# A change to a kernel

A Trainium2 kernel in raw Bass. Each change is traced through the code before it is run; then its result is given, and at the end why.

## The inputs

From the reference program:

~~~python
kernel_name = 'mk_sandwich_d1_jaxref_r8_52352d'
_drawn_inputs = setup_inputs
def setup_inputs(seed: int=0):
    np.random.seed(seed)
    _w = jnp.asarray
    def _L0_attn_setup():
        import jax, jax.numpy as jnp
        import numpy as np
        import math
        B, T, E = (2, 256, 256)
        G, QPG, D = (4, 4, 128)
        def sinusoidal_pe(t, d, dtype):
            pos = jnp.arange(t, dtype=jnp.float32)[:, None]
            i = jnp.arange(0, d, 2, dtype=jnp.float32)
            inv_freq = jnp.exp(-(jnp.log(10000.0) * i / d))
            ang = pos * inv_freq
            pe = jnp.zeros((t, d), dtype=jnp.float32)
            pe = pe.at[:, 0::2].set(jnp.sin(ang)).at[:, 1::2].set(jnp.cos(ang))
            return pe.astype(dtype)
        key = jax.random.key(seed)
        ks = jax.random.split(key, 6)
        s = lambda fan_in: 1.0 / math.sqrt(fan_in)
        return {'x': jax.random.normal(ks[0], (B, T, E), dtype=jnp.float32), 'wq': jax.random.uniform(ks[1], (E, G * QPG * D), jnp.float32, -s(E), s(E)), 'bq': jax.random.uniform(ks[2], (G * QPG * D,), jnp.float32, -s(E), s(E)), 'wkv': jax.random.uniform(ks[3], (E, 2 * G * D), jnp.float32, -s(E), s(E)), 'bkv': jax.random.uniform(ks[4], (2 * G * D,), jnp.float32, -s(E), s(E)), 'wo': jax.random.uniform(ks[5], (G * QPG * D, E), jnp.float32, -s(G * QPG * D), s(G * QPG * D))}
    _L0_attn_in = _L0_attn_setup()
    def _L0_ffn_setup():
        import jax, jax.numpy as jnp
        import numpy as np
        H = 256
        F = 176
        E = 64
        TOP_K = 6
        CAP = 64
        SCALE = 1.0
        F_SH = 2 * F
        B, S = (1, 256)
        key = jax.random.key(seed)
        ks = jax.random.split(key, 8)
        s = 0.02
        return {'hidden_states': jax.random.normal(ks[0], (B, S, H), jnp.float32), 'gate_w': jax.random.normal(ks[1], (E, H), jnp.float32) * s, 'w_gate': jax.random.normal(ks[2], (E, H, F), jnp.float32) * s, 'w_up': jax.random.normal(ks[3], (E, H, F), jnp.float32) * s, 'w_down': jax.random.normal(ks[4], (E, F, H), jnp.float32) * s, 'sh_gate': jax.random.normal(ks[5], (F_SH, H), jnp.float32) * s, 'sh_up': jax.random.normal(ks[6], (F_SH, H), jnp.float32) * s, 'sh_down': jax.random.normal(ks[7], (H, F_SH), jnp.float32) * s}
    _L0_ffn_in = _L0_ffn_setup()
    _d = {'L0_attn_x': _L0_attn_in['x'], 'L0_attn_wq': _L0_attn_in['wq'], 'L0_attn_bq': _L0_attn_in['bq'], 'L0_attn_wkv': _L0_attn_in['wkv'], 'L0_attn_bkv': _L0_attn_in['bkv'], 'L0_attn_wo': _L0_attn_in['wo'], 'L0_ffn_gate_w': _L0_ffn_in['gate_w'], 'L0_ffn_w_gate': _L0_ffn_in['w_gate'], 'L0_ffn_w_up': _L0_ffn_in['w_up'], 'L0_ffn_w_down': _L0_ffn_in['w_down'], 'L0_ffn_sh_gate': _L0_ffn_in['sh_gate'], 'L0_ffn_sh_up': _L0_ffn_in['sh_up'], 'L0_ffn_sh_down': _L0_ffn_in['sh_down']}
    _x0 = _d['L0_attn_x']
    _d['L0_attn_x'] = jax.random.normal(jax.random.fold_in(jax.random.key(seed), 1), (8, 512, 256), dtype=_x0.dtype)
    del _x0
    return _d
def setup_inputs(seed=0):
    import zlib
    import numpy as np
    out = dict(_drawn_inputs(seed))
    spreads = {}
    factors = {'L0_attn_bq': 2.822,
     'L0_ffn_gate_w': 3.506,
     'L0_ffn_w_gate': 2.861,
     'L0_ffn_w_up': 2.748,
     'L0_ffn_w_down': 2.758}
    for name, (base, spread) in spreads.items():
        noise = np.random.default_rng([zlib.crc32(name.encode()), seed]).standard_normal(out[name].shape)
        drawn = base * np.exp(spread * noise) if base else spread * noise
        out[name] = jnp.asarray(drawn.astype(out[name].dtype))
    for name, factor in factors.items():
        out[name] = (out[name] * factor).astype(out[name].dtype)
    return out
~~~

## The kernel

This version passes the check below. Parts that the changes do not touch are left out, as marked.

~~~python
from contextlib import ExitStack
import concourse.bass as bass
from concourse import mybir
F32 = mybir.dt.float32
F32R = mybir.dt.float32r
BF16 = mybir.dt.bfloat16
I32 = mybir.dt.int32
U32 = mybir.dt.uint32
ALU = mybir.AluOpType
ACT = mybir.ActivationFunctionType
AX = mybir.AxisListType.X
P = 128
TOP_K = 6
CAP = 64
# ... lines 15 to 17 left out
class Chan:
    def __init__(self, bank, full, taken):
        self.bank, self.full, self.taken = bank, full, taken
def build(nc, x, wq, bqT, wkv, bkvT, wo, gwT, w_in, w_out, sgT, suT, sdT, consts, out):
    NB, T, E = x.shape
    NQ = wq.shape[1] // P
    NG = wkv.shape[1] // (2 * P)
# ... lines 25 to 27 left out
    NE, F = 2 * w_in.shape[0], w_in.shape[4] // 2
    FS = sgT.shape[1]
    NT = NB * T
    FCH = [(f, min(P, FS - f)) for f in range(0, FS, P)]
    NF = len(FCH)
    HT = T // 2
# ... lines 34 to 37 left out
    SUMROWS = NT + TRASH
    S4 = float(P) ** -0.25
    N = NB * NQ
    NP = NE // 2
    LAST = NB - 1
    assert T == 512 and E == 256 and F % 2 == 0 and NE == 64 and NQ == 16 and NG == 4 and NF == 3
    table = nc.dram_tensor("token_table", [NT + 1, ROW], F32, kind="Internal").ap()
    x2_dram = nc.dram_tensor("x2_rows", [NT, E], F32, kind="Internal").ap()
# ... lines 46 to 49 left out
    table_rows = table[0:NT, :].rearrange("(b i p) e -> b p i e", p=P, i=TT)
    ffn_rows = sums[0:NT, :].rearrange("(b i p) e -> b p i e", p=P, i=TT)
    x2_runs = x2_dram.rearrange("(b p i) e -> b p i e", p=P, i=TT)
    sum_runs = [sums[a * SUMROWS:a * SUMROWS + NT, :].rearrange("(b p i) e -> b p i e", p=P, i=TT)
                for a in range(2)]
    out_runs = out.rearrange("b (p i) e -> b p i e", p=P)
    with ExitStack() as ctx:
        def sem(name):
            return ctx.enter_context(nc.semaphore(name))
# ... lines 59 to 61 left out
        def place(name, shape, dt):
            size = 4 if dt in (F32, F32R, I32, U32) else 2
            for n in shape[1:]:
                size *= n
            t = nc.alloc_sbuf_tensor_at(name, shape, dt, offset=at[0])
            at[0] += (size + 31) // 32 * 32
            return t
        weights_at = at[0]
        wq_h, wq_l = (place(f"wq_{s}", [P, EC, NQ * P], F32R) for s in "hl")
        wkv_h, wkv_l = (place(f"wkv_{s}", [P, EC, 2 * NG * P], F32R) for s in "hl")
        wkv_end = at[0]
        wo_h, wo_l = (place(f"wo_{s}", [P, NQ, E], F32R) for s in "hl")
        weights_end = at[0]
        sg_h, sg_l = (place(f"sg_{s}", [P, EC, FS], F32R) for s in "hl")
        su_h, su_l = (place(f"su_{s}", [P, EC, FS], F32R) for s in "hl")
        sd_h, sd_l = (place(f"sd_{s}", [P, NF, E], F32R) for s in "hl")
        gw = place("gw", [P, EC, 2, NE], F32R)
        ident = place("ident", [P, P], F32)
# ... lines 80 to 85 stand in the diff
        work_at = at[0]
        xn_h, xn_l = (place(f"xn_{s}", [P, EC, T], F32R) for s in "hl")
        k_both = place("k_both", [P, 2, 2, T], F32R)
        k_h, k_l = (k_both[:, s] for s in range(2))
        v_h, v_l = (place(f"v_{s}", [P, TT, NG * P], F32R) for s in "hl")
        heads_at = at[0]
        q_sum = place("q_sum", [P, T], F32)
        q_h, q_l = (place(f"q_{s}", [P, 2, T], F32R) for s in "hl")
        tri = [P * (i * (i + 1) // 2) for i in range(TT + 1)]
        prob = place("prob", [P, 2, tri[TT]], F32)
        PLACES = (3, 3, 2, 2)
        inv2 = [P * sum(PLACES[k] * (TT - k) for k in range(j)) for j in range(TT + 1)]
# ... lines 98 to 122 left out
        keys = place("keys", [P, CAP + T], F32)
# ... lines 124 to 128 left out
        zero_f = keys[:, CAP:CAP + ROW]
# ... lines 130 to 155 left out
        firsts = [place("firsts0", [P, NP // 2, CAP], F32)]
        assert at[0] <= weights_end
        at[0] = heads_end
        firsts.append(place("firsts1", [P, NP // 2, CAP], F32))
        assert at[0] <= stage_at
        at[0] = stage_at
        NX, ND = 8, 4
        dsum = [place(f"dsum{i}", [P, E], F32) for i in range(ND)]
        at[0] = stage_at
        gate_s, up_s = ([place(f"{n}{k}", [P, HT], F32) for k in range(2)] for n in ("gate_s", "up_s"))
        GATHERS_CLEAR = 4
        at[0] = tail_at + NX * ROW * 4 - 4 * HT * 4
        assert at[0] >= tail_at + GATHERS_CLEAR * ROW * 4
        sig_p, act_p = ([place(f"{n}{k}", [P, HT], F32) for k in range(2)] for n in ("sig_p", "act_p"))
        at[0] = tail_at
        xg = [place(f"xg{i}", [P, ROW], F32) for i in range(NX)]
        xt = [place(f"xt{i}", [P, EC, P], F32) for i in range(2)]
        logit_b = nc.alloc_sbuf_tensor_at("logit_b", [P, 2, NE + 2], F32, offset=at[0] - 2 * EC * P * 4)
# ... lines 174 to 182 stand in the diff
        idx_g = place("idx_g", [P, NP], I32)
        idx_s = place("idx_s", [P, NP], I32)
        after_experts = at[0]
        x2b_h, x2b_l = (place(f"x2b_{s}", [P, EC, HT], F32R) for s in "hl")
        ab_h, ab_l = (place(f"ab_{s}", [P, NF, HT], F32R) for s in "hl")
        sig_b = place("sig_b", [P, HT], F32)
        gated_b = place("act_b", [P, HT], F32)
        sig_t = place("sig_t", [P, HT], F32)
        gated_t = place("act_t", [P, HT], F32)
        mirror = place("mirror", [P, CAP], F32)
        list_t = place("list_t", [P, NE], F32)
        assert at[0] <= heads_end, (at[0], heads_end)
# ... lines 195 to 207 left out
        bank = {n: ctx.enter_context(nc.psum_tensor(f"bank_{n}", [P, 512], F32))
# ... lines 209 to 211 left out
        dma_const, dma_zero, dma_x = sem("dma_const"), sem("dma_zero"), sem("dma_x")
        dma_ident, dma_bias, dma_pe = sem("dma_ident"), sem("dma_bias"), sem("dma_pe")
        dma_wq = sem("dma_wq")
        dma_stage = [sem(f"dma_stage{i}") for i in range(3)]
        dma_x2, dma_rows, dma_x2in = sem("dma_x2"), sem("dma_rows"), sem("dma_x2in")
        dma_ffn = [sem(f"dma_ffn{k}") for k in range(2)]
        dma_firsts, dma_firsts_in = sem("dma_firsts"), sem("dma_firsts_in")
        dma_w = [sem(f"dma_w{s}") for s in range(NW)]
        dma_g = [sem(f"dma_g{i}") for i in range(NX)]
        dma_s, dma_out = [sem(f"dma_s{i}") for i in range(2)], sem("dma_out")
        dma_f = [sem(f"dma_f{b}") for b in range(NB)]
        zero_made = sem("zero_made")
        consts_made = sem("consts_made")
        split_high, split_low, rest_low = sem("split_high"), sem("split_low"), sem("rest_low")
        rest_made = sem("rest_made")
        exp_made, row_inv, prob_made = (sem(n) for n in ("exp_made", "row_inv", "prob_made"))
        pt_high, values_in = (sem(n) for n in ("pt_high", "values_in"))
        o_high, o_low, out_in, y0_out, y1_out = (
            sem(n) for n in ("o_high", "o_low", "out_in", "y0_out", "y1_out"))
        pos_high, pos_low = sem("pos_high"), sem("pos_low")
        xn_high, v_high, x2_high = sem("xn_high"), sem("v_high"), sem("x2_high")
        var_made, inv_made = sem("var_made"), sem("inv_made")
        x_normed, y_normed, x2_made, x2_normed = (
            sem(n) for n in ("x_normed", "y_normed", "x2_made", "x2_normed"))
        top_made, mask_made, router_exp, weights_made = (
            sem(n) for n in ("top_made", "mask_made", "router_exp", "weights_made"))
        tanh_raw = sem("tanh_raw")
        lists_made, dma_mirror = sem("lists_made"), sem("dma_mirror")
        tanh_made, gate_made, a_high, a_low = ([sem(f"{n}{k}") for k in range(2)]
                                               for n in ("tanh_made", "gate_made", "a_high", "a_low"))
# ... lines 242 to 247 stand in the diff
        same_made, target_made, second_made, same_in = (
            sem(f"e_{n}") for n in ("same_made", "target_made", "second_made", "same_in"))
        sum_dve, stats_made, bias_made, final_normed, final_made = (
            sem(n) for n in ("sum_dve", "stats_made", "bias_made", "final_normed", "final_made"))
        vec_step, pool_step = sem("vec_step"), sem("pool_step")
        ring = [Chan(bank[n], sem(f"{n}_full"), sem(f"{n}_taken")) for n in RING]
        BESIDE = {
            (0, 1): ("v", 0, 0), (1, 0): ("v", 0, 1), (3, 1): ("k", 1), (4, 2): ("v", 1, 0), (5, 2): ("v", 1, 1),
            (6, 1): ("x2t", 0), (6, 2): ("rt", 0), (7, 1): ("k", 2), (7, 2): ("mt", 0), (8, 0): ("gu", 0, 0),
            (8, 1): ("gu", 0, 1), (8, 2): ("gu", 0, 2), (9, 0): ("sd", 0), (9, 1): ("x2t", 1), (9, 2): ("rt", 1),
            (10, 0): ("mt", 1), (10, 1): ("gu", 1, 0), (10, 2): ("gu", 1, 1), (11, 0): ("k", 3),
            (11, 2): ("gu", 1, 2), (13, 1): ("sd", 1), (14, 0): ("tx", 0), (14, 1): ("tx", 1), (15, 0): ("k", 0)}
# ... lines 260 to 309 left out
        def o_parts(u):
            return [slice(0, T)] if u < N - 1 else [slice(0, HT), slice(HT, T)]
        def out_tiles(u):
            return (o_h[:], o_l[:]) if u < N - 1 else (q_h[:, 0, :], q_l[:, 0, :])
        def out_bank(u):
            return bank["o"] if u < N - 1 else use("out", u)[0]
# ... lines 316 to 347 left out
        LEFT = {step: Chan(bank[n], sem(f"{n}_gate_full"), sem(f"{n}_gate_taken"))
                for step, n in ((("gu", L1, 0, 0), "y0"), (("gu", L1, 0, 1), "y1"), (("gu", LAST, 1, 0), "o"))}
        def use(*step):
            if step in LEFT:
                c = LEFT[step]
                return c.bank, c.full, c.taken, 0
            u, place_ = divmod(USE[step], len(ring))
            c = ring[place_]
            return c.bank, c.full, c.taken, u
# ... lines 357 to 398 left out
        for k in range(2):
            for c in range(EC):
                src = stage[c][:, 0:2 * NG * P].rearrange("p (g two d) -> p g two d", two=2, d=P)
                hi, lo = (t[:, c, :].rearrange("p (g two d) -> p g two d", two=2, d=P) for t in (wkv_h, wkv_l))
                parts.append((c, src[:, :, k, :], hi[:, :, k, :], lo[:, :, k, :], (S4, 1.0)[k]))
        def wq_parts(k, first, end):
            for c in range(EC):
                cols = slice(k * n + first, k * n + end)
# ... lines 407 to 445 left out
        NZ = 16 * (-(-(2 * SUMROWS - NT) // ZERO_PER) + 1)
        def sync_program(sp):
            def load_piece(n):
# ... lines 449 to 452 left out
                for src, a, w, rowsn in sources:
                    dst = stage[i][0:rowsn, a:a + w]
                    if len(src.shape) == 3:
                        dst = dst.rearrange("p (c f) -> p c f", c=src.shape[1])
                    sp.dma_start(dst, src).then_inc(dma_stage[i], 16)
            def load_const(t, c0, n, landed):
                sp.dma_start(t, consts[:, c0:c0 + n]).then_inc(landed, 16)
            c0 = 2 * P + T + HT + 2
            mirror_in = consts[0:CAP, c0:c0 + CAP]
            sp.dma_start(xio[:], x_rows[0]).then_inc(dma_x, 16)
            load_piece(0)
            load_piece(1)
            load_const(ident[:], 0, P, dma_ident)
            sp.dma_start(bq_s[:], bqT).then_inc(dma_bias, 16)
            sp.dma_start(bkv_s[:], bkvT).then_inc(dma_bias, 16)
            quarter = NQ * P // 4
            for first, landed in ((0, dma_wq), (quarter, dma_stage[2])):
                src = wq[:, first:first + quarter].rearrange("(c p) n -> p c n", p=P)
                dst = stage[2][:].rearrange("p (c n) -> p c n", c=EC)[:, :, first:first + quarter]
                sp.dma_start(dst, src).then_inc(landed, 16)
                if not first:
                    load_const(pe_t[:], P, T, dma_pe)
# ... lines 475 to 480 stand in the diff
            zero_left, per, n0 = 2 * SUMROWS - NT, ZERO_PER, NT
            while zero_left:
                m = min(per, zero_left)
                if m >= P:
                    m = m // P * P
                    sp.dma_start(sums[n0:n0 + m, :].rearrange("(p r) e -> p r e", p=P),
                                 zero_f[:, 0:E].rearrange("p (o e) -> p o e", o=1).to_broadcast([P, m // P, E])
                                 ).then_inc(dma_zero, 16)
                else:
                    sp.dma_start(sums[n0:n0 + m, :], zero_f[0:m, 0:E]).then_inc(dma_zero, 16)
                n0 += m
                zero_left -= m
            sp.dma_start(table[NT:NT + 1, :], zero_f[0:1, 0:ROW]).then_inc(dma_zero, 16)
# ... lines 494 to 525 left out
            def load_pair(j):
# ... lines 527 to 530 left out
                for rows_ in (slice(0, SPREAD), slice(SPREAD, F2)):
# ... lines 532 to 542 left out
            sp.dma_start(mirror[0:CAP, :], mirror_in).then_inc(dma_mirror, 16)
# ... lines 544 to 550 left out
            sp.wait_ge(tok_made, 1)
            sp.dma_start(firsts_dram.rearrange("o (j c) -> (o j) c", c=CAP), tok2[0:NE:2, 0:CAP]
# ... lines 553 to 556 left out
            n = NP // 2 * CAP
# ... lines 558 to 562 left out
            for j in range(NW, NP):
                load_pair(j)
            sp.wait_ge(dma_x2, 16 * NB)
            for b in range(NB):
                sp.wait_ge(down_in, NP // NW * NW + 1 + b * 5 // 8)
# ... lines 568 to 570 left out
            def store_out(b, parts=1):
                for k in range(parts):
                    q = slice(TT // parts * k, TT // parts * (k + 1))
# ... lines 574 to 576 left out
            for copy in range(2):
                sp.wait_ge(dma_s[copy], 16 * (NP // 2))
# ... lines 579 to 587 left out
        def tensor_program(pe):
            def mm(o, l, r, start=False, stop=False):
                return pe.matmul(o, l, r, start=start, stop=stop, skip_group_check=True)
            def mm3(o, l, r, start):
                mm(o, l[0], r[0], start=start)
                mm(o, l[0], r[1])
                return mm(o, l[1], r[0], stop=True)
            def turn_x(b, c):
# ... lines 596 to 599 left out
                for i in range(TT):
                    last = pe.transpose(bk[:, i * P:(i + 1) * P], xio[:, i, c * P:(c + 1) * P], ident[:])
# ... lines 602 to 621 left out
            def make_v(b, half, s2):
# ... lines 623 to 626 left out
                views = [w[:, :, :].rearrange("p c (g two d) -> p c g two d", two=2, d=P)[:, :, g0:g0 + ng, 1, :]
# ... lines 628 to 641 left out
            def scores(n, i):
# ... lines 643 to 651 left out
                if i == 0:
                    mm(bk[:, 0:2 * P].rearrange("p (s k) -> p s k", s=2), q_h[:, r, 0:P], k_both[:, :, g % 2, 0:P],
                       start=True)
                    mm(bk[:, 0:P], q_l[:, r, 0:P], k_h[:, g % 2, 0:P], stop=True).then_inc(full, 1)
# ... lines 656 to 658 left out
            def turn(n, j):
# ... lines 660 to 664 left out
                for i in range(j, TT):
                    last = pe.transpose(bk[:, (i - j) * P:(i - j + 1) * P],
                                        prob[:, r, tri[i] + j * P:tri[i] + (j + 1) * P], ident[:])
# ... lines 668 to 692 left out
            def project_out(u):
# ... lines 694 to 698 left out
                for r in range(2):
# ... lines 700 to 702 left out
                    for i in range(2):
                        at_ = slice(r * HT + i * P, r * HT + (i + 1) * P)
                        last = mm3(bank[f"y{half}"][:, i * E:(i + 1) * E], [o_[:, at_] for o_ in out_tiles(u)],
                                   [w[:, h + r, :] for w in (wo_h, wo_l)], start=h == r == i == 0)
                last.then_inc(out_in, 1)
            def turn_x2(b, k):
# ... lines 709 to 711 left out
                for c in range(EC):
                    for i in range(2):
                        last = pe.transpose(bk[:, c * HT + i * P:c * HT + (i + 1) * P],
                                            rows[:, 2 * k + i, c * P:(c + 1) * P], ident[:])
                last.then_inc(full, 1)
            def route(b, k):
# ... lines 718 to 724 left out
                for i in range(2):
                    o_ = bk[:, 2 * i * NE:2 * (i + 1) * NE]
                    for c in range(EC):
                        xh, xl = (a[:, c, i * P:(i + 1) * P] for a in (x2h, x2l))
                        mm(o_, xh, gw[:, c, :, :].rearrange("p s n -> p (s n)"), start=c == 0)
                        last = mm(o_[:, 0:NE], xl, gw[:, c, 0, :], stop=c == EC - 1)
                last.then_inc(full, 1)
            def turn_mask(b, k):
# ... lines 733 to 735 left out
                for i in range(2):
                    last = pe.transpose(bk[0:NE, i * P:(i + 1) * P], mask[:, 2 * k + i, :], ident[:])
                last.then_inc(full, 1)
            def turn_last_masks():
# ... lines 740 to 742 left out
                for i in range(2):
                    last = pe.transpose(bk[:, i * P:(i + 1) * P], mask[:, 2 * i:2 * i + 2, :].rearrange("p l n -> p (l n)"), ident[:])
                last.then_inc(full, 1)
            def turn_lists():
# ... lines 747 to 749 left out
                mm(bk[0:CAP, 0:NE], first[NE:2 * NE, :], ident[NE:2 * NE, NE:2 * NE], start=True, stop=True
# ... lines 751 to 755 left out
                mm(bk[0:NE, 0:CAP], list_t[0:CAP, :], mirror[0:CAP, :], start=True, stop=True).then_inc(full, 1)
# ... lines 757 to 782 left out
            for n in range(WARM):
                mm(bank["o"][:, 0:E], zero_f[:, 0:P], zero_f[:, 0:E], start=True, stop=True)
# ... lines 785 to 787 left out
            for n in range(2):
                mm(bank["o"][:, 0:E], zero_f[:, 0:P], zero_f[:, 0:E], start=True, stop=True)
# ... lines 790 to 868 left out
            pe.wait_ge(var_made, VARS.index(("x2", LAST, 1)) + 1)
            gate_up(L1, 0, 1, (0,))
            route(LAST, 1)
            gate_up(L1, 0, 1, (1,))
            gate_up(LAST, 1, 0)
            turn_last_masks()
            shared_down(L1, 1)
            gate_up(LAST, 1, 1)
            gate_up(LAST, 1, 2)
            shared_down(L1, 0)
            gate_up(LAST, 0, 0)
            turn_lists()
# ... lines 881 to 890 stand in the diff
                bk = bank[f"y{j % 2}"]
                if j > 1:
                    pe.wait_ge(xt_made, j - 1)
                pe.wait_ge(dma_g[j % NX], 16 * (j // NX + 1))
                src = xg[j % NX][:, 0:E].rearrange("p (m c) -> p m c", c=EC)
                for c in range(EC):
                    last = pe.transpose(bk[:, c * P:(c + 1) * P], src[:, :, c], ident[:])
                last.then_inc(x_turned, 1)
            def expert_in(j):
                r, bk = j % 2, bank[f"s{j % 2}"]
                if j > 1:
                    pe.wait_ge(act_made, j - 1)
                pe.wait_ge(xt_made, j + 1)
                pe.wait_ge(dma_w[j % NW], 48 * (j // NW + 1))
                for u in range(2):
                    for c in range(EC):
                        last = mm(bk[u * CAP:(u + 1) * CAP, 0:2 * F], xt[r][:, c, u * CAP:(u + 1) * CAP],
                                  w_gu[j % NW][:, u, c, :], start=c == 0, stop=c == EC - 1)
                last.then_inc(gate_in, 1)
            def activations_turn(j):
                r, bk = j % 2, bank["of"[j % 2]]
# ... lines 912 to 915 left out
                for c in range(2):
                    last = pe.transpose(bk[0:F2, c * P:(c + 1) * P], src[:, :, c], ident[:])
                last.then_inc(act_turned, 1)
            def expert_out(j):
                r, bk = j % 2, bank[f"t{j % 2}"]
# ... lines 921 to 923 left out
                for u in range(2):
                    for c in range(2):
                        last = mm(bk[u * CAP:(u + 1) * CAP, 0:E], atr[r][0:F2, c, u * CAP:(u + 1) * CAP],
                                  w_dn[j % NW][0:F2, u, c, :], start=c == 0, stop=c == 1)
                last.then_inc(down_in, 1)
            def add_second(j):
                pe.wait_ge(same_made, j + 1)
                pe.wait_ge(second_made, j + 1)
                mm(bank[f"t{j % 2}"][0:CAP, 0:E], same[j % 2][CAP:2 * CAP, :], dsum[j % ND][CAP:2 * CAP, :], stop=True
# ... lines 933 to 936 left out
            for j in range(NP):
                if j + 1 < NP:
                    expert_in(j + 1)
                activations_turn(j)
                if j + 2 < NP:
# ... lines 942 to 945 left out
            add_second(NP - 1)
        def scalar_program(act):
# ... lines 948 to 1000 left out
            def y_out(b):
# ... lines 1002 to 1007 left out
                act.activation(rows[:, 0:2, 0:E], bank["y0"][:].rearrange("p (i e) -> p i e", i=2), ACT.Copy
# ... lines 1009 to 1193 left out
            def expert_turn(j):
                act.wait_ge(x_turned, j + 1)
                act.activation(xt[j % 2][:, :, :].rearrange("p c n -> p (c n)"), bank[f"y{j % 2}"][:, 0:EC * P],
                               ACT.Copy).then_inc(xt_made, 1)
            def expert_act(j):
                act.wait_ge(gate_in, j + 1)
                act.activation(ex[j % 2][:], bank[f"s{j % 2}"][:, 0:F], ACT.Tanh, scale=0.5).then_inc(gate_tanh, 1)
            def activations_turn(j):
                act.wait_ge(act_turned, j + 1)
                act.activation(atr[j % 2][0:F2, :, :].rearrange("p c n -> p (c n)"), bank["of"[j % 2]][0:F2, 0:2 * P],
                               ACT.Copy).then_inc(atr_made, 1)
            def expert_out(j):
# ... lines 1206 to 1208 left out
                act.activation(dsum[j % ND][CAP:2 * CAP, :], bank[f"t{j % 2}"][CAP:2 * CAP, 0:E], ACT.Copy
                               ).then_inc(second_made, 1)
            def first_out(j):
                act.wait_ge(same_in, j + 1)
                act.activation(dsum[j % ND][0:CAP, :], bank[f"t{j % 2}"][0:CAP, 0:E], ACT.Copy).then_inc(d_made, 1)
# ... lines 1214 to 1216 left out
            for j in range(NP):
                if j + 1 < NP:
                    expert_act(j + 1)
                activations_turn(j)
                if j + 2 < NP:
# ... lines 1222 to 1225 left out
            first_out(NP - 1)
# ... lines 1227 to 1231 left out
        def vector_program(dve):
            steps = [0]
            def done(instruction):
                steps[0] += 1
                instruction.then_inc(vec_step, 1)
                dve.wait_ge(vec_step, steps[0])
            def split(n):
                _, src, hi, lo, scale = parts[n]
                dve.wait_ge(split_high, n + 1)
                dve.scalar_tensor_tensor(out=lo, in0=src, scalar=scale, in1=plain(hi), op0=ALU.mult, op1=ALU.subtract
                                         ).then_inc(split_low, 1)
            def variance(sources, statt, mvt, nwt):
# ... lines 1244 to 1246 left out
                done(last)
# ... lines 1248 to 1250 left out
            def normed(o, s_, i):
                return dve.tensor_scalar(o, s_, mv[:, i, 0:1], nw[:, 0, i:i + 1], ALU.subtract, ALU.mult)
# ... lines 1253 to 1281 left out
            def position(step, bias):
# ... lines 1283 to 1286 left out
                dve.scalar_tensor_tensor(out=sum_of(step), in0=bk[:], scalar=bias, in1=pe_t[:], op0=ALU.add, op1=ALU.add
# ... lines 1288 to 1300 left out
            def narrow_rest(n):
                bk, full, _, u = use("s", n, 0)
                dve.wait_ge(full, u + 1)
                dve.tensor_tensor(prob[:, n % 2, 0:P], bk[:, P:2 * P], causal[:, T - P:T], ALU.add).then_inc(rest_made, 1)
            def maxima(n, i):
                bk, full, taken, u = use("s", n, i)
                r, w = n % 2, (i + 1) * P
                if i == 0:
                    dve.wait_ge(rest_made, n + 1)
                    dve.tensor_tensor_reduce(out=prob[:, r, 0:P], in0=bk[:, 0:P], in1=prob[:, r, 0:P],
                                             scale=-1.0, scalar=BIG, op0=ALU.add, op1=ALU.min,
# ... lines 1312 to 1314 left out
                dve.tensor_tensor_reduce(out=prob[:, r, tri[i]:tri[i + 1]], in0=bk[:, 0:w], in1=causal[:, T - w:T],
                                         scale=-1.0, scalar=BIG, op0=ALU.add, op1=ALU.min,
# ... lines 1317 to 1326 left out
            def output_low(u):
                g = u // 2 * 2 % NQ // QPG
                high, low = out_tiles(u)
                for cols in o_parts(u):
                    made = use("out", u)[2] if cols.start and u == N - 1 else o_low
                    dve.wait_ge(o_high, u + 1)
                    dve.scalar_tensor_tensor(out=low[:, cols], in0=out_bank(u)[:, cols],
                                             scalar=bkv_s[:, 2 * g + 1:2 * g + 2], in1=plain(high[:, cols]),
                                             op0=ALU.add, op1=ALU.subtract).then_inc(made, 1)
            def y_out(b):
# ... lines 1337 to 1341 left out
                dve.tensor_copy(rows[:, 2:4, 0:E], bank["y1"][:].rearrange("p (i e) -> p i e", i=2)).then_inc(y1_out, 1)
# ... lines 1343 to 1350 left out
            def route(b, k):
                bk, full, taken, u = use("rt", b, k)
                k2 = slice(2 * k, 2 * k + 2)
# ... lines 1354 to 1360 left out
                done(dve.tensor_copy(left[:, :, 0:NE], halves[:, :, 1, :]))
                dve.tensor_tensor(logits[:, :, 0:NE], halves[:, :, 0, :], left[:, :, 0:NE], ALU.add).then_inc(taken, 1)
# ... lines 1363 to 1365 left out
                done(last)
                dve.tensor_scalar(rmax[:, k2], top8[:, :, 2:3].rearrange("p i o -> p (i o)"), -1.0, None, ALU.mult
# ... lines 1368 to 1370 left out
                done(last)
                where = slice(k, TT, 2) if b == LAST else k2
                dve.tensor_scalar(mask[:, where, :], left[:, :, 0:NE], -BIG, None, ALU.is_equal).then_inc(mask_made, 1)
            def turn_mask(b, k):
                bk, full, taken, u = use("mt", b, k)
                k2 = slice(2 * k, 2 * k + 2)
# ... lines 1377 to 1379 left out
                dve.scalar_tensor_tensor(out=keys[0:NE, CAP + k * HT:CAP + (k + 1) * HT], in0=key_row[0:NE, :],
                                         scalar=float(NT - b * T - k * HT), in1=bk[0:NE, 0:HT],
                                         op0=ALU.add, op1=ALU.mult).then_inc(taken, 1)
# ... lines 1383 to 1385 left out
                done(dve.reciprocal(pinv[:, k2], psum_[:, k2]))
                for i in range(2):
                    o_ = rows[:, 2 * k + i, E:ROW]
                    last = dve.tensor_scalar(o_, o_, pinv[:, 2 * k + i:2 * k + i + 1], None, ALU.mult)
                last.then_inc(weights_made, 1)
            def pick(b, r):
# ... lines 1392 to 1395 left out
                o_, span = first[0:NE, 8 * r:8 * r + 8], keys[0:NE, :]
                done(dve.max(o_, span))
                if r < CAP // 8 - 1:
                    done(dve.match_replace(span, o_, span, 0.0))
                else:
                    done(dve.tensor_copy(keys[0:NE, 0:CAP], first[0:NE, :]))
            def turn_last_masks():
                bk, full, taken, u = use("mt", LAST, 0)
                dve.wait_ge(full, u + 1)
                dve.scalar_tensor_tensor(out=keys[:, CAP:CAP + HT], in0=key_row[:], scalar=lane_base[:, 0:1],
                                         in1=bk[:, 0:HT], op0=ALU.add, op1=ALU.mult).then_inc(taken, 1)
                dve.wait_ge(taken, u + 1)
            def pick_last():
                span = keys[:, 0:CAP + HT]
                for r in range(CAP // 8):
                    o_ = first[:, 8 * r:8 * r + 8]
                    found = dve.max(o_, span)
                    if r < CAP // 8 - 1:
                        done(found)
                        done(dve.match_replace(span, o_, span, 0.0))
# ... lines 1416 to 1421 left out
                dve.tensor_tensor(keys[0:NE, 0:CAP], first[0:NE, :], bk[0:NE, 0:CAP], ALU.max).then_inc(taken, 1)
# ... lines 1423 to 1425 left out
            def gate_silu(b, k, n):
# ... lines 1427 to 1430 left out
                done(dve.scalar_tensor_tensor(out=s_, in0=s_, scalar=1.0, in1=bk[0:fn, 0:HT], op0=ALU.add,
                                              op1=ALU.mult))
            def gate_up(b, k, n):
# ... lines 1434 to 1440 left out
                dve.scalar_tensor_tensor(out=ac[0:fn, :], in0=s_[0:fn, :], scalar=0.5,
                                         in1=bk[0:fn, HT:2 * HT], op0=ALU.mult, op1=ALU.mult).then_inc(taken, 1)
# ... lines 1443 to 1456 left out
            dve.memset(causal[:, 0:T - P], 0.0)
            dve.memset(logit[:, :, NE:NE + 2], BIG)
            dve.memset(keys[:, 0:CAP], 0.0)
            for k in range(2):
                dve.memset(lane_base[k * NE:(k + 1) * NE, :], float(NT - LAST * T - k * HT))
# ... lines 1462 to 1466 left out
            bk = bkv_s[:].rearrange("p (g two) -> p g two", two=2)[:, :, 0]
            dve.tensor_scalar(bk, bk, S4, None, ALU.mult)
            dve.tensor_scalar(bq_s[:], bq_s[:], S4, None, ALU.mult).then_inc(consts_made, 1)
            split(2)
            xn_split(0, 0)
            xn_split(0, 1)
            split(3)
            dve.wait_ge(consts_made, 1)
            split(4)
            split(5)
            dve.wait_ge(dma_pe, 16)
            make_k(0, 0)
            make_q(0)
            split(6)
            split(7)
            make_q(1)
            dve.wait_ge(dma_const, 3 * 16)
            def even_step(m):
                quiet_step(m, 0)
                taken_out(m - 1, 2)
                if m == 2:
                    split(n_q + 1)
                taken_out(m - 1, 3)
                if has(m - 1):
                    inverse(m - 1, 0)
                if has(m - 2):
                    turned_low(m - 2, 1)
                if has(m):
                    maxima(m, 3)
                if m == 0:
                    for n in range(3):
                        split(n_o + n)
# ... lines 1499 to 1573 left out
            def y_block(i):
                return bank[f"y{i // 2}"][:, i % 2 * E:(i % 2 + 1) * E]
            def variance_half(blocks, k, statt, mvt):
                for i in half(k):
                    last = dve.bn_stats(statt[:, i, :], blocks(i))
                done(last)
# ... lines 1580 to 1582 left out
            def add_y(k):
                dve.wait_ge(inv_made, VARS.index(("y", LAST, k)) + 1)
                for i in half(k):
                    last = dve.scalar_tensor_tensor(out=xio[:, i, :], in0=y_block(i), scalar=nw[:, 0, i:i + 1],
                                                    in1=xio[:, i, :], op0=ALU.mult, op1=ALU.add)
                done(last)
            def norm_half(k):
                dve.wait_ge(inv_made, VARS.index(("x2", LAST, k)) + 1)
                for i in half(k):
                    last = dve.tensor_scalar(rows[:, i, 0:E], xio[:, i, :], mv2[:, i, 0:1], nw2[:, 0, i:i + 1],
                                             ALU.subtract, ALU.mult)
# ... lines 1594 to 1600 left out
                add_y(k)
                variance_half(lambda i: xio[:, i, :], k, stat2, mv2)
            dve.wait_ge(dma_rows, 16 * LAST)
            norm_half(0)
            gate_up(L1, 1, 2)
            norm_half(1)
            turn_x2(LAST, 0)
            gate_up(L1, 0, 2)
            turn_x2(LAST, 1)
            for k in range(2):
                route(LAST, k)
            turn_last_masks()
            dve.wait_ge(router_exp, 2 * LAST + 2)
# ... lines 1614 to 1638 stand in the diff
            s_, a_ = sig_p[r][0:fn, :], act_p[r][0:fn, :]
            dve.wait_ge(gates_out, step + 1)
            done(dve.tensor_tensor(s_, s_, gate_s[r][0:fn, :], ALU.mult))
            dve.wait_ge(gates_made, step)
            b2, k2, n2 = GATES[step - 2]
            dve.wait_ge(a_low[lane_of(b2, k2)], NF * nth(b2, k2) + n2 + 1)
            dve.tensor_tensor(a_, s_, up_s[r][0:fn, :], ALU.mult).then_inc(gates_made, 1)
            b, k, n_ = GATES[-1]
            bk, _, _, _ = use("gu", b, k, n_)
            lane_, fn_ = lane_of(b, k), FCH[n_][1]
            high, low, s_, made = lane(b, k)
            dve.wait_ge(gates_out, len(GATES))
            done(dve.scalar_tensor_tensor(out=s_[0:fn_, :], in0=s_[0:fn_, :], scalar=1.0, in1=bk[0:fn_, 0:HT], op0=ALU.add,
                                          op1=ALU.mult))
            dve.wait_ge(gates_made, len(GATES) - 1)
# ... lines 1654 to 1663 stand in the diff
                dve.wait_ge(a_low[lane_], NF * nth(b, k) + n)
                dve.tensor_tensor(low[0:fn, n, :], made_, plain(high[0:fn, n, :]), ALU.subtract).then_inc(a_low[lane_], 1)
            def targets(j):
                r, at_ = j % 2, slice(CAP, 2 * CAP)
                done(dve.tensor_reduce(twice[r][at_, :], same[r][at_, :], AX, ALU.max))
                dve.scalar_tensor_tensor(out=idx_s[at_, j:j + 1], in0=twice[r][at_, :], scalar=second[at_, 2, j:j + 1],
                                         in1=second[at_, 1, j:j + 1], op0=ALU.mult, op1=ALU.add
                                         ).then_inc(target_made, 1)
            def expert_act(j):
                r, bk = j % 2, bank[f"s{j % 2}"]
                gate, up = bk[:, 0:F], bk[:, F:2 * F]
                x_ = ex[r][:]
                dve.wait_ge(dma_g[j % NX], 16 * (j // NX + 1))
                for u in range(2):
                    q = slice(u * CAP, (u + 1) * CAP)
                    e = E + 2 * j + u
                    last = dve.tensor_scalar(half_w[r][q, :], xg[j % NX][q, e:e + 1], 0.5, None, ALU.mult)
# ... lines 1681 to 1683 left out
                dve.scalar_tensor_tensor(out=x_, in0=x_, scalar=1.0, in1=gate, op0=ALU.add, op1=ALU.mult)
                if j > 1:
                    dve.wait_ge(same_in, j - 1)
                at_ = slice(CAP, 2 * CAP)
                if not j:
                    dve.wait_ge(dma_firsts_in, 32)
                k, m = divmod(j, NP // 2)
                dve.tensor_scalar(same[r][at_, :], firsts[k][at_, m, :], second[at_, 0, j:j + 1], None,
                                  ALU.is_equal).then_inc(same_made, 1)
# ... lines 1693 to 1695 left out
                dve.scalar_tensor_tensor(out=ag[r][:], in0=x_, scalar=half_w[r][:], in1=up, op0=ALU.mult,
                                         op1=ALU.mult).then_inc(act_made, 1)
            for j in range(NP):
                expert_act(j)
                targets(j)
            def add_sums(b):
                dve.wait_ge(dma_f[b], 32)
                dve.tensor_tensor(fa[b][:], fa[b][:], fb[b][:], ALU.add).then_inc(sum_dve, 1)
# ... lines 1704 to 1712 left out
            def bias(b):
                dve.wait_ge(inv_made, len(VARS) + b + 1)
                dve.scalar_tensor_tensor(out=fnw[b][:, 1, :], in0=fmv[b % 2][:, :, 0:1].rearrange("p i o -> p (i o)"),
                                         scalar=-1.0, in1=fnw[b][:, 0, :], op0=ALU.mult, op1=ALU.mult
                                         ).then_inc(bias_made, 1)
            def residual_out(b, parts=1):
                for k in range(parts):
# ... lines 1720 to 1722 left out
                    q = slice(TT // parts * k, TT // parts * (k + 1))
                    dve.tensor_tensor(fa[b][:, q, :], fa[b][:, q, :], fx[b][:, q, :], ALU.add).then_inc(final_made, 1)
# ... lines 1725 to 1735 left out
            own = slice(TT // 2, TT)
            for k in range(TT)[own]:
                last = dve.tensor_scalar(fa[LAST][:, k, :], fa[LAST][:, k, :], fmv[LAST % 2][:, k, 0:1],
                                         fnw[LAST][:, 0, k:k + 1], ALU.subtract, ALU.mult)
            done(last)
            dve.wait_ge(final_normed, TT * LAST + TT // 2)
            for q in (slice(0, TT // 2), own):
                dve.tensor_tensor(fa[LAST][:, q, :], fa[LAST][:, q, :], fx[LAST][:, q, :], ALU.add).then_inc(final_made, 1)
        def gpsimd_program(pool):
            steps, variances = [0], [0]
            def done(instruction):
                steps[0] += 1
                instruction.then_inc(pool_step, 1)
                pool.wait_ge(pool_step, steps[0])
            def position(l_, h_, step):
                p_ = POS[step]
                pool.wait_ge(pos_high, p_ + 1)
                for cols in (slice(T - P, T), slice(0, T - P)):
# ... lines 1754 to 1759 left out
            def normalise(n, i):
# ... lines 1761 to 1763 left out
                pool.tensor_tensor(p_, p_, rinv[:, r, i:i + 1].to_broadcast([P, (i + 1) * P]), ALU.mult
                                   ).then_inc(prob_made, 1)
            def inverse_root(mvt, nwt, n):
# ... lines 1767 to 1769 left out
                done(pool.tensor_scalar(y, mvt[:, 0:n, 1:2].rearrange("p i o -> p (i o)"), EPS, None, ALU.add))
                pool.tensor_tensor(y, y, minus_half[:, 0:n], ALU.pow).then_inc(inv_made, 1)
            def inverse_root_half(mvt, nwt, k):
                variances[0] += 1
                pool.wait_ge(var_made, variances[0])
                q = slice(2 * k, 2 * k + 2)
                y = nwt[:, 0, q]
                done(pool.tensor_scalar(y, mvt[:, q, 1:2].rearrange("p i o -> p (i o)"), EPS, None, ALU.add))
                pool.tensor_tensor(y, y, minus_half[:, 0:2], ALU.pow).then_inc(inv_made, 1)
            def add_x(b):
                pool.wait_ge(dma_x, 16 * x_again(b))
                pool.wait_ge(y_normed, b + 1)
                pool.tensor_tensor(xio[:], xio[:], rows[:, :, 0:E], ALU.add).then_inc(x2_made, 1)
# ... lines 1783 to 1809 left out
            done(pool.memset(minus_half[:], -0.5))
# ... lines 1811 to 1858 left out
            def gate_product(step):
# ... lines 1860 to 1863 left out
                done(pool.tensor_tensor(s_, s_, gate_s[r][0:fn, :], ALU.mult))
                pool.tensor_tensor(a_, s_, up_s[r][0:fn, :], ALU.mult).then_inc(gates_made, 1)
# ... lines 1866 to 1883 left out
            done(pool.tensor_tensor(shift[:], mv[:, :, 0:1].rearrange("p i o -> p (i o)"), nw[:, 0, :], ALU.mult))
            pool.tensor_scalar(shift[:], shift[:], -1.0, None, ALU.mult).then_inc(shift_made, 1)
# ... lines 1886 to 1891 left out
            pool.wait_ge(gather_made, 1)
            pool.wait_ge(dma_rows, 16 * NB)
            pool.wait_ge(dma_zero, NZ)
            def gather(j):
# ... lines 1896 to 1900 left out
                pool.indirect_dma_start(
                    xg[j % NX][:], None, table, bass.IndirectOffsetOnAxis(idx_g[:, j:j + 1].bitcast(U32), 0)
                ).then_inc(dma_g[j % NX], 16)
            def scatter(j):
# ... lines 1905 to 1911 left out
                pool.indirect_dma_start(
                    sums, bass.IndirectOffsetOnAxis(idx_s[:, j:j + 1].bitcast(U32), 0), dsum[j % ND][:], None,
                    compute_op=ALU.add).then_inc(dma_s[j % 2], 16)
            for j in range(NX - 1):
                gather(j)
            for j in range(NP):
                if j + NX - 1 < NP:
# ... lines 1919 to 1938 left out
def shape_constants(T, d, NT, cap):
    import numpy as np
    half = T // 2
    pos = np.arange(T, dtype=np.float32)[:, None]
    i = np.arange(0, d, 2, dtype=np.float32)
    inv_freq = np.exp(-(np.log(np.float32(10000.0)) * i / np.float32(d))).astype(np.float32)
    ang = (pos * inv_freq).astype(np.float32)
    pe = np.zeros((T, d), np.float32)
    pe[:, 0::2], pe[:, 1::2] = np.sin(ang), np.cos(ang)
    ident = np.eye(d, dtype=np.float32)
    pe_t = (pe.T * np.float32(float(d) ** -0.25)).astype(np.float32)
    keys = np.broadcast_to(-np.arange(half, dtype=np.float32), (d, half))
    copy_of = (np.arange(d) // 2 % 2 * (NT + 2 * cap)).astype(np.float32)
    copy_at = np.stack([copy_of, copy_of + NT], axis=1).astype(np.float32)
# ... lines 1953 to 1959 stand in the diff
    n, e, f = both.shape
    return both.reshape(n // 2, 2, e // 2, 2, f).transpose(0, 2, 1, 3, 4)
def pairs_out(w_down):
    n, f, e = w_down.shape
    return w_down.reshape(n // 2, 2, f // 2, 2, e).transpose(0, 2, 1, 3, 4)
def kernel(**inputs):
    import numpy as np
    import concourse.bacc as bacc
    from concourse.bass_utils import run_bass_kernel_spmd
    a = {k: np.asarray(v) for k, v in inputs.items()}
    x = a["L0_attn_x"]
    B, T, E = x.shape
    nq = a["L0_attn_wq"].shape[1] // P
    arrays = {
# ... lines 1974 to 1985 left out
        "consts": shape_constants(T, P, B * T, CAP),
    }
    arrays = {k: np.ascontiguousarray(v) for k, v in arrays.items()}
    nc = bacc.Bacc("TRN2", target_bir_lowering=False, num_devices=1,
                    dynamic_dma_scratch_size=8192)
    args = [nc.dram_tensor(f"in_{k}", v.shape, mybir.dt.from_np(v.dtype), kind="ExternalInput").ap()
            for k, v in arrays.items()]
    out = nc.dram_tensor("out_0", x.shape, F32, kind="ExternalOutput").ap()
# ... lines 1994 to 1996 left out
~~~

## The check

Each version is built for the chip and then run in the instruction-level simulator with its race detector on. The run must end, and the outputs must be finite and agree with the reference within bounds. A version can fail by a data race, a semaphore race, a deadlock, NaN or inf, wrong values, a read of memory that it has not written, or a refusal by the build. The simulator fills memory that was never written with NaN and refuses most reads of bytes that still belong to an earlier tile.

## Change 1, to the kernel above

~~~diff
--- before.py
+++ after.py
@@ -80,6 +80,7 @@
         pe_t = place("pe_t", [P, T], F32)
         key_row = place("key_row", [P, HT], F32)
         copy_at = place("copy_at", [P, 2], F32)
+        slot_row = place("slot_row", [P, CAP], F32)
         causal = place("causal", [P, T], F32)
         bq_s = place("bq_s", [P, NQ], F32)
         bkv_s = place("bkv_s", [P, 2 * NG], F32)
@@ -174,9 +175,9 @@
         ex = [place(f"ex{i}", [P, F], F32) for i in range(2)]
         half_w = [place(f"half_w{i}", [P, 1], F32) for i in range(2)]
         ag = [place(f"ag{i}", [P, F], F32) for i in range(2)]
-        tok2 = place("tok2", [P, 2 * CAP], F32)
-        sct2 = place("sct2", [P, 2 * CAP], F32)
-        aside2 = place("aside2", [P, 2 * CAP], F32)
+        tok2 = place("tok2", [P, CAP], F32)
+        sct2 = place("sct2", [P, CAP], F32)
+        aside2 = place("aside2", [P, CAP], F32)
         second = place("second", [P, 3, NP], F32)
         same = [place(f"same{i}", [P, CAP], F32) for i in range(2)]
         twice = [place(f"twice{i}", [P, 1], F32) for i in range(2)]
@@ -242,6 +243,7 @@
         shift_made, sums_inverted, gather_made = sem("shift_made"), sem("sums_inverted"), sem("gather_made")
         tok_made, gates_out, gates_made = (sem(n) for n in ("tok_made", "gates_out", "gates_made"))
         slots_made, slots_turned, index_made = sem("slots_made"), sem("slots_turned"), sem("index_made")
+        aside_made = sem("aside_made")
         x_turned, xt_made, gate_in, gate_tanh, half_made, act_made, act_turned, atr_made, down_in, d_made = (
             sem(f"e_{n}") for n in ("x_turned", "xt_made", "gate_in", "gate_tanh", "half_made", "act_made",
                                     "act_turned", "atr_made", "down_in", "d_made"))
@@ -475,6 +477,7 @@
             load_const(causal[:, T - P:T], P + T + HT, P, dma_const)
             load_const(key_row[:], P + T, HT, dma_const)
             load_const(copy_at[:], 2 * P + T + HT, 2, dma_const)
+            load_const(slot_row[:], consts.shape[1] - CAP, CAP, dma_const)
             for n in range(3, 6):
                 load_piece(n)
             sp.wait_ge(zero_made, 1)
@@ -881,10 +884,16 @@
             gate_up(LAST, 0, 1)
             gate_up(LAST, 0, 2)
             pe.wait_ge(use("gu", LAST, 1, 0)[2], 1)
+            def turn_slots(k, t):
+                for u in range(2):
+                    last = mm(bank["o"][u * CAP:(u + 1) * CAP, k * NP:(k + 1) * NP], t[0:NE, :], ident[0:NE, u:NE:2],
+                              start=True, stop=True)
+                return last
+            pe.wait_ge(tok_made, 1)
+            turn_slots(0, tok2).then_inc(slots_turned, 1)
             pe.wait_ge(slots_made, 1)
-            pe.transpose(bank["o"][:, 0:NE], tok2[0:NE, :], ident[0:NE, 0:NE])
-            pe.transpose(bank["o"][:, NE:2 * NE], sct2[0:NE, :], ident[0:NE, 0:NE])
-            pe.transpose(bank["o"][:, 2 * NE:3 * NE], aside2[0:NE, :], ident[0:NE, 0:NE]).then_inc(slots_turned, 1)
+            turn_slots(1, sct2)
+            turn_slots(2, aside2).then_inc(slots_turned, 1)
             shared_down(LAST, 1)
             shared_down(LAST, 0)
             def expert_turn(j):
@@ -1614,25 +1623,18 @@
             dve.reciprocal(pinv[:], psum_[:]).then_inc(sums_inverted, 1)
             pick_last()
             key = keys[0:NE, 0:CAP]
-            slot = key_row[0:NE, 0:2 * CAP]
-            for u in range(2):
-                at_ = slice(u * CAP, (u + 1) * CAP)
-                tok = dve.tensor_scalar(tok2[0:NE, at_], key, -1.0, float(NT), ALU.mult, ALU.add)
-                if not u:
-                    tok.then_inc(tok_made, 1)
-                last = dve.scalar_tensor_tensor(out=aside2[0:NE, at_], in0=key, scalar=0.0, in1=slot[:, at_],
-                                                op0=ALU.is_equal, op1=ALU.mult)
-            done(last)
+            slot = slot_row[0:NE, :]
+            dve.tensor_scalar(tok2[0:NE, :], key, -1.0, float(NT), ALU.mult, ALU.add).then_inc(tok_made, 1)
+            dve.scalar_tensor_tensor(out=aside2[0:NE, :], in0=key, scalar=0.0, in1=slot, op0=ALU.is_equal,
+                                     op1=ALU.mult).then_inc(aside_made, 1)
+            turned = bank["o"][:, 0:3 * NP].rearrange("p (k j) -> p k j", k=3)
+            dve.wait_ge(slots_turned, 1)
+            dve.tensor_copy(idx_g[:], turned[:, 0, :]).then_inc(gather_made, 1)
+            dve.wait_ge(aside_made, 1)
             done(dve.scalar_tensor_tensor(out=sct2[0:NE, :], in0=tok2[0:NE, :], scalar=copy_at[0:NE, 0:1],
                                           in1=aside2[0:NE, :], op0=ALU.add, op1=ALU.subtract))
             dve.scalar_tensor_tensor(out=aside2[0:NE, :], in0=sct2[0:NE, :], scalar=copy_at[0:NE, 1:2],
                                      in1=slot, op0=ALU.subtract, op1=ALU.add).then_inc(slots_made, 1)
-            dve.wait_ge(slots_turned, 1)
-            turned = bank["o"][:, 0:3 * NE].rearrange("p (k j two) -> p k j two", k=3, two=2)
-            for u in range(2):
-                at_ = slice(u * CAP, (u + 1) * CAP)
-                last = dve.tensor_copy(idx_g[at_, :], turned[at_, 0, :, u])
-            last.then_inc(gather_made, 1)
             step = len(GATES) - 2
             b, k, n = GATES[step]
             r, fn = step % 2, FCH[n][1]
@@ -1654,10 +1656,11 @@
             dve.wait_ge(a_low[lane_], NF * nth(b, k))
             dve.scalar_tensor_tensor(out=made[0:fn_, :], in0=s_[0:fn_, :], scalar=0.5, in1=bk[0:fn_, HT:2 * HT],
                                      op0=ALU.mult, op1=ALU.mult).then_inc(gates_made, 1)
-            dve.tensor_copy(idx_s[0:CAP, :], turned[0:CAP, 1, :, 0])
+            dve.wait_ge(slots_turned, 2)
+            dve.tensor_copy(idx_s[0:CAP, :], turned[0:CAP, 1, :])
             at_ = slice(CAP, 2 * CAP)
-            dve.tensor_copy(second[at_, 0:2, :], turned[at_, 0:2, :, 1])
-            dve.tensor_scalar(second[at_, 2, :], turned[at_, 2, :, 1], -1.0, None, ALU.mult).then_inc(index_made, 1)
+            dve.tensor_copy(second[at_, 0:2, :], turned[at_, 0:2, :])
+            dve.tensor_scalar(second[at_, 2, :], turned[at_, 2, :], -1.0, None, ALU.mult).then_inc(index_made, 1)
             dve.wait_ge(index_made, 1)
             for made_, fn, n in ((a_, fn, n), (made[0:fn_, :], fn_, n_)):
                 dve.wait_ge(a_high[lane_], NF * nth(b, k) + n + 1)
@@ -1953,7 +1956,8 @@
     causal = np.where(np.arange(d)[None, :] > np.arange(d)[:, None], MASKED, 0.0).astype(np.float32)
     mirror = np.zeros((d, cap), np.float32)
     mirror[np.arange(cap), cap - 1 - np.arange(cap)] = 1.0
-    return np.ascontiguousarray(np.concatenate([ident, pe_t, keys, causal, copy_at, mirror], axis=1))
+    slot_row = -(np.arange(cap)[None, :] + cap * (np.arange(d) % 2)[:, None]).astype(np.float32)
+    return np.ascontiguousarray(np.concatenate([ident, pe_t, keys, causal, copy_at, mirror, slot_row], axis=1))
 def pairs_in(w_gate, w_up):
     import numpy as np
     both = np.concatenate([w_gate, w_up], axis=2)
~~~

### Trace

1. Hunks in order.
   - SBUF: a new `slot_row` [P, 64] F32 is placed before `causal`.
   - `tok2`, `sct2`, `aside2` shrink from 128 to 64 columns.
   - New semaphore `aside_made`.
   - Sync program: one more `load_const` into `slot_row`, counted on `dma_const`.
   - Tensor program: three transposes into `bank["o"]` become `turn_slots` matmuls in two stages, with `slots_turned` raised twice.
   - Vector program: token, aside and target computation is reshaped, and the `idx_g` copy moves ahead of `sct2`.
   - Vector program, later: a wait `slots_turned >= 2` and new indexing for `idx_s` and `second`.
   - Host: `slot_row` is appended to `consts`.

2. Space. `slot_row` adds 256 bytes per partition ahead of the work area, and the three list tiles give back 3 * 256 = 768 bytes further on. Growth is small, and the full total cannot be formed from the printed lines.

3. Host columns. The old array ended with `mirror`, 64 columns wide, at `2 * P + T + HT + 2`. The new one appends 64 columns, so `consts.shape[1] - CAP` is the first column of `slot_row`. The mirror offset `c0` is counted from the front and does not move. Row d holds -(c + 64 * (d % 2)). The old operand was `key_row[0:NE, u * CAP + c]`, which is -(64u + c). The row parity now plays the part of u, so the values agree if the turn picks rows by parity.

4. `turn_slots`. For u = 0 the moving operand is `ident[0:NE, 0:NE:2]`, 64 by 32, and the stationary is `t[0:NE, :]`, 64 by 64. The output at [c, j] is t[2j, c], on partitions 0 to 63. For u = 1 it is t[2j + 1, c] on partitions 64 to 127. Columns are 0-31, 32-63 and 64-95 for k = 0, 1, 2, so `turned[:, k, j]` reads the right element. Expert e = 2j + u has parity u, matching `slot_row`.
   Each matmul has `start=True`. The Trainium skill's PSUM page says this clears written bits over the bank and quadrants but not data. No group accumulates here, so later starts leave the columns of k = 0 intact.

5. Does the split stage deadlock? PE waits `tok_made` 1, raised by the first DVE instruction after `pick_last`, and then raises `slots_turned` to 1. DVE waits 1, copies `idx_g`, waits `aside_made`, makes `sct2`, and raises `slots_made`. PE then raises `slots_turned` to 2, which DVE awaits only after the gate work. The old code also had PE wait on DVE and DVE wait on PE at this place, and `turn_lists()` is issued on PE before either wait. No cycle appears among the printed lines.

6. Ordering of reads.
   - `sct2` reads `tok2`: DVE has passed `slots_turned` 1, which follows PE's wait on `tok_made`.
   - `sct2` reads `aside2`: covered by `aside_made`.
   - The second write of `aside2` follows `done` on `sct2`.
   - PE's later writes to bank o against the DVE read for `idx_g`: PE waits on `slots_made`, from an instruction three places behind the copy. DVE is a strict FIFO by the Trainium skill's tensor engine page, and that copy is followed by a `done` wait on a later instruction.
   - The SP read `tok2[0:NE:2, 0:CAP]` still fits the 64-column tile and follows `tok_made`.
   - `second` and `idx_s` read bank o after `slots_turned` 2.

7. Who fills `slot_row`, and which wait covers it? The writer is `load_const(slot_row[:], consts.shape[1] - CAP, CAP, dma_const)`. The printed increments on `dma_const` are `causal`, `key_row`, `copy_at` and now `slot_row`: 4 * 16 = 64. Before the change there were three, total 48, and the printed DVE line `dve.wait_ge(dma_const, 3 * 16)` was exact. The diff does not alter that line, so the threshold stays 48 while the total is 64.

8. Can the wait be met wrongly? All four loads are issued from SP with no wait between them, so they can be in flight together. Each has its partitions spread over the 16 DMA engines. The Trainium skill's DMA page states that completion is not FIFO per issuing engine, and that when DMAs in flight share a semaphore a later one's early engine completions can fill the count for an earlier one. With 16 + 16 + 10 + 6 increments the value is 48 while `copy_at` is missing 6 shares and `slot_row` 10. So 48 no longer stands for a definite set of three loads. Neither the landing of `causal`, `key_row` and `copy_at` nor that of `slot_row` follows from it.

9. Does another line close it? `aside2`'s instruction reads `slot_row` after `pick_last`, and no printed wait for `dma_const` at 64 stands before it. Later waits are on other semaphores (`dma_rows`, `router_exp`, `slots_turned`). SP's own later `wait_ge(zero_made, 1)` concerns the memset, not the load. Hidden lines might hold another wait, but one behind the printed wait at 48 cannot mend it, where the different increments already compete.

10. Remaining places. fp32 matmul operands in SBUF with start partitions 0 are legal, and outputs start at partitions 0 and 64. `tensor_copy` from PSUM into I32 `idx_g` keeps one PSUM input. The slices starting at partition 64 keep input and output in the same quadrants.

11. Ranking. The lists, turn and index arithmetic hold. The fault is the shared `dma_const` count: four unordered loads against a wait for three. It is met early, at the DVE wait on 48 before the main steps, on every schedule in the sense that several increment sets can satisfy it. The read of `slot_row`, with no printed wait at 64 before it, follows much later. The forecast is a semaphore race reported at that wait.

Verdict before the run: it fails with a semaphore race (chance of passing: 6 in 100).

### Result

The version failed with a semaphore race.

~~~text
SemaphoreRace: DVE (I-6724) waits for semaphore $100 dma_const >= 48, which can be met by SP (I-239) (incremented it to 16), SP (I-240) (incremented it to 32), SP (I-241) (incremented it to 48) and also by SP (I-240) (incremented it to 32), SP (I-241) (incremented it to 48), SP (I-242) (incremented it to 64): on hardware the wait may pass after either.
~~~

## Trying a fix

Steps 7 and 8 found this: semaphore $100 dma_const is raised by SP I-239 to I-242, now 64 in all, while DVE I-6724 still waits for 48. The repair here counts all four loads, which also covers the later read of slot_row.

~~~diff
--- before.py
+++ after.py
@@ -1490,5 +1490,5 @@
             split(7)
             make_q(1)
-            dve.wait_ge(dma_const, 3 * 16)
+            dve.wait_ge(dma_const, 4 * 16)
             def even_step(m):
                 quiet_step(m, 0)
~~~

At 64 every increment of the four printed loads is needed, so no other set can meet the wait, and it stands before all uses of slot_row. SP issues the four without a printed wait between them, so no deadlock follows. No space or semaphore is added. The risk left is a hidden wait at 48 on another engine, or a second fault in the two-stage turn; the printed order of both stages holds. Chance of passing: 85 in 100.

The patched version passed the check.

The run confirms that a threshold of 64 removes the reported race and that no further fault stopped this version in the simulator; the patched version was not run on a chip. The patch cures the fault and keeps the whole change. The vector engine now also waits for `slot_row` there, long before `aside2` first needs it. The forecast's hidden wait at 48 did not show.

## Why change 1 failed

The rule is that, for DMA loads in flight together on one semaphore, a wait must count every increment that is ordered neither after the wait nor after the increments that it counts. The four loads here have no such order, so the wait must equal their sum. This rests on the message and on the DMA page named in step 8. Before the change the three printed loads summed to exactly the awaited 48, which protected `causal`, `key_row` and `copy_at`. By that page a chip could read stale constants too; that is not run.

The trace in hindsight. The forecast was right. Steps 7 and 8 decided it. One count is off: in step 6 the instruction that raises `slots_made` is two vector instructions behind the `idx_g` copy (`sct2`, then `aside2`), not three; the ordering argued there does not depend on it. Step 9's `slot_row` read, with no printed wait at 64 before the patch, is covered in the patched version by the raised wait. Step 2 left the space total unformed because lines are left out; the patched version, with the same placements, was built.

To carry over. When a change adds a DMA load to a semaphore that other loads share, recount its increments and compare every wait's threshold with the new total. For loads in flight together, a wait below the total is safe only if each increment that it leaves out is ordered after the wait or after the increments that it counts; otherwise more than one set of increments can meet it.
